# A change to a kernel

A Trainium2 kernel in raw Bass. Each change is traced through the code before it is run; then its result is given, and at the end why.

## The inputs

From the reference program:

~~~python
kernel_name = 'mk_gnn_preln_d1_gnn_r32_480b9d'
_drawn_inputs = setup_inputs
def setup_inputs(seed: int=0):
    np.random.seed(seed)
    _w = jnp.asarray
    def _rec_inputs():
        import jax
        import jax.numpy as jnp
        _gk = jax.random.key(seed)
        x = -0.000202 + 1 * jax.random.normal(jax.random.fold_in(_gk, 1), (50000, 128), jnp.float32)
        src = jax.random.randint(jax.random.fold_in(_gk, 2), (50000,), 0, 50000, jnp.int32)
        dst = jax.random.randint(jax.random.fold_in(_gk, 3), (50000,), 0, 50000, jnp.int32)
        _o = jnp.argsort(dst, stable=True)
        src = src[_o]
        dst = dst[_o]
        edge_type_32 = jax.random.randint(jax.random.fold_in(_gk, 12), (50000,), 0, 32, jnp.int32)
        edge_weight1 = jax.random.uniform(jax.random.fold_in(_gk, 13), (50000, 1), jnp.float32, 0.0, 0.999998)
        return (x, src, dst, edge_type_32, edge_weight1)
    x, src, dst, edge_type_32, edge_weight1 = _rec_inputs()
    def _L0_gnn_setup():
        import jax, jax.numpy as jnp
        import numpy as np
        N, E, D, F, R, B = (50000, 50000, 128, 128, 32, 8)
        key = jax.random.key(seed)
        ks = jax.random.split(key, 9)
        h = jax.random.normal(ks[0], (N, D), dtype=jnp.float32)
        src = jax.random.randint(ks[1], (E,), 0, N, dtype=jnp.int32)
        dst = jax.random.randint(ks[2], (E,), 0, N, dtype=jnp.int32)
        etype = jax.random.randint(ks[3], (E,), 0, R, dtype=jnp.int32)
        norm = jax.random.uniform(ks[4], (E, 1), dtype=jnp.float32)
        weight = jax.random.normal(ks[5], (B, D, F), dtype=jnp.float32) * (2.0 / (D + F)) ** 0.5
        w_comp = jax.random.normal(ks[6], (R, B), dtype=jnp.float32) * (2.0 / (R + B)) ** 0.5
        loop_weight = jax.random.normal(ks[7], (D, F), dtype=jnp.float32) * (2.0 / (D + F)) ** 0.5
        h_bias = jnp.zeros((F,), dtype=jnp.float32)
        return {'h': h, 'src': src, 'dst': dst, 'etype': etype, 'norm': norm, 'weight': weight, 'w_comp': w_comp, 'loop_weight': loop_weight, 'h_bias': h_bias}
    _L0_gnn_all = _L0_gnn_setup()
    _L0_gnn_in = {k: v for k, v in _L0_gnn_all.items() if k in ('weight', 'w_comp', 'loop_weight', 'h_bias')}
    del _L0_gnn_all
    return {'x': x, 'src': src, 'dst': dst, 'edge_type_32': edge_type_32, 'edge_weight1': edge_weight1, 'L0_gnn_weight': _L0_gnn_in['weight'], 'L0_gnn_w_comp': _L0_gnn_in['w_comp'], 'L0_gnn_loop_weight': _L0_gnn_in['loop_weight'], 'L0_gnn_h_bias': _L0_gnn_in['h_bias']}
def setup_inputs(seed=0):
    import zlib
    import numpy as np
    out = dict(_drawn_inputs(seed))
    spreads = {'L0_gnn_h_bias': (0.0, 0.1)}
    factors = {}
    for name, (base, spread) in spreads.items():
        noise = np.random.default_rng([zlib.crc32(name.encode()), seed]).standard_normal(out[name].shape)
        drawn = base * np.exp(spread * noise) if base else spread * noise
        out[name] = jnp.asarray(drawn.astype(out[name].dtype))
    for name, factor in factors.items():
        out[name] = (out[name] * factor).astype(out[name].dtype)
    return out
~~~

## The kernel

This version passes the check below. Parts that the changes do not touch are left out, as marked.

~~~python
from contextlib import ExitStack
import numpy as np
import concourse.bass as bass
from concourse import mybir
ALU = mybir.AluOpType
ACT = mybir.ActivationFunctionType
F32 = mybir.dt.float32
BF16 = mybir.dt.bfloat16
I32 = mybir.dt.int32
AX_X = mybir.AxisListType.X
P = 128
G = 4
RING = 3
EPS = 1e-5
CHUNKS = 2
NRING = 4
LRING = 8
SEG_P = 96
def sweep(eng, count, step, ring=RING, peel=5):
    for g in range(min(peel, count)):
        step(g, g // ring, g % ring)
    rounds = max(0, (count - peel) // ring)
    if rounds:
        with eng.Fori(0, rounds) as i:
            for k in range(peel, peel + ring):
                step(i * ring + k, i + k // ring, k % ring)
    for g in range(peel + ring * rounds, count):
        step(g, g // ring, g % ring)
def hold(eng, passed):
    eng.sem_inc(passed, 1)
def round_before(n, q, k=1, ring=RING):
    return n + (q - k) // ring
def round_after(n, q, ring=RING):
    return n + (q + 1) // ring
def beyond(g, n):
    return isinstance(g, int) and g >= n
def is_before(g, n):
    return isinstance(g, int) and g < n
def build_layer(nc, x, src, dst, etype, norm, weight, w_comp, loop_weight, bias, out):
    N, D = x.shape
    E = src.shape[0]
    R, B = w_comp.shape
    F = loop_weight.shape[1]
    NT = -(-E // P)
    NT = -(-NT // G) * G
    NG = NT // G
    EP = NT * P
    FULL_P, REST = E // NT, E % NT
    NW = -(-N // P)
    LAST = N - (NW - 1) * P
    NGW = -(-NW // G)
    SEG = SEG_P * CHUNKS
    LO = 32
    HI = -(-(NW + 1) // LO)
    DST_PAD = HI * LO * P - 1
    NODE_ROWS = (NW + 1) * P
    DUMMY = EP + NODE_ROWS
    ROWS = DUMMY + P
    C = F + 1
    assert D == P and F == P and R * G == P and 2 * G * P <= 1024 and B == 8
    assert REST > 0 and EP - E <= SEG and NG > RING and NGW > LRING and LRING % NRING == 0
    msgs = nc.dram_tensor("msgs", [ROWS, C], F32, kind="Internal").ap()
    first_row = nc.dram_tensor("first_row", [HI * LO, 1], I32, kind="Internal").ap()
    mode = nc.dram_tensor("mode", [1, 1], I32, kind="Internal").ap()
    ctx = ExitStack()
    with ctx:
        def sb(name, shape, dt=F32):
            return ctx.enter_context(nc.sbuf_tensor(name, shape, dt))
        def psum(name, shape, dt=F32):
            return ctx.enter_context(nc.psum_tensor(name, shape, dt))
        def sem(name):
            return ctx.enter_context(nc.semaphore(name))
# ... lines 73 to 79 left out
        ones = sb("ones", [P, P])
        eps_col = sb("eps_col", [P, 1])
        win_i = sb("win_i", [P, NGW * G], I32)
        win_off = sb("win_off", [P, NGW * G])
# ... lines 84 to 88 left out
        type_f = sb("type_f", [P, NT])
        norm_all = sb("norm_all", [P, NT])
        dst_i = sb("dst_i", [P, NT], I32)
        dst_f = sb("dst_f", [P, NT])
# ... lines 93 to 95 left out
        lo_i = sb("lo_i", [P, NT], I32)
        hi_b = sb("hi_b", [P, NT], BF16)
        lo_b = sb("lo_b", [P, NT], BF16)
        hi_hot = sb("hi_hot", [P, HI, NT], BF16)
        lo_hot = sb("lo_hot", [P, LO, NT], BF16)
        falls = sb("falls", [P, NT])
        bad = sb("bad", [P, 4])
        hist = sb("hist", [HI, LO])
        upto = sb("upto", [HI, LO])
        start = sb("start", [HI, LO])
        start_c = sb("start_c", [HI, LO])
        start_i = sb("start_i", [HI, LO], I32)
        before = sb("before", [HI, 1])
        big = sb("big", [HI, LO])
        row_tab = sb("row_tab", [1, HI * LO], I32)
        mode_f = sb("mode_f", [P, 1])
        mode_i = sb("mode_i", [P, 1], I32)
        xg = sb("xg", [P, RING, G, D])
        stats = sb("stats", [P, RING, G, 6])
        mv = sb("mv", [P, RING, G, 2])
        neg_mean = sb("neg_mean", [P, RING, G])
        std = sb("std", [P, RING, G])
        rstd = sb("rstd", [P, RING, G])
        h = sb("h", [P, RING, G, D])
        hT = sb("hT", [P, RING, G, P])
        idx = sb("idx", [P, RING, G], I32)
        hot = sb("hot", [P, RING, G, R])
        hotT = sb("hotT", [P, RING, P])
        gain = sb("gain", [P, RING, G])
        mix = sb("mix", [P, RING, G, B])
        z = sb("z", [P, RING, 3, F])
        u = sb("u", [P, RING, F])
        sum_a = sb("sum_a", [P, RING, F])
        sum_b = sb("sum_b", [P, RING, F])
        msg = sb("msg", [P, RING, G, C])
        xw = sb("xw", [P, LRING, G, D])
        nstats = sb("nstats", [P, NRING, G, 6])
        nmv = sb("nmv", [P, NRING, G, 2])
        nstd = sb("nstd", [P, NRING, G])
        nrstd = sb("nrstd", [P, NRING, G])
        shift = sb("shift", [P, NRING, G])
        hw = sb("hw", [P, NRING, G, D])
        hwT = sb("hwT", [P, NRING, G, P])
        seg = sb("seg", [P, LRING, G, CHUNKS, C])
        rel = sb("rel", [SEG_P, NRING, G, CHUNKS])
        pick = sb("pick", [P, NRING, G, CHUNKS, P])
        res = sb("res", [P, NRING, G, F])
# ... lines 143 to 148 left out
        cc = sb("cc", [P, 8])
# ... lines 150 to 154 left out
        hwT_ps = [hT_ps[:, :, :], mix_ps[:, :].rearrange("p (t e) -> p t e", t=G)]
        s_cst = sem("s_cst")
        passed = {e: sem(f"passed_{e}") for e in ("sp", "pool", "dve")}
        s_clr = sem("s_clr")
        s_num = sem("s_num")
        s_src = sem("s_src")
        s_ld = sem("s_ld")
        s_wt = sem("s_wt")
        s_con = sem("s_con")
        s_meta = sem("s_meta")
        s_hist = sem("s_hist")
        s_start = sem("s_start")
        s_off = sem("s_off")
        s_tab = sem("s_tab")
        s_idx = sem("s_idx")
        s_gather = [sem(f"s_gather{i}") for i in range(RING * G)]
        s_bn = sem("s_bn")
        s_mean = sem("s_mean")
        s_hot = sem("s_hot")
        s_std = sem("s_std")
        s_small = sem("s_small")
        s_mix = sem("s_mix")
        s_relu = sem("s_relu")
        s_hotT = sem("s_hotT")
        s_hotT_sb = sem("s_hotT_sb")
        s_mix_ps = sem("s_mix_ps")
        s_hT = sem("s_hT")
        s_hT_sb = sem("s_hT_sb")
        s_y_high = sem("s_y_high")
        s_y = sem("s_y")
        s_z_high = sem("s_z_high")
        s_z = sem("s_z")
        s_u = sem("s_u")
        s_a = sem("s_a")
        s_b = sem("s_b")
        s_msg = sem("s_msg")
        s_dcol = sem("s_dcol")
        s_mst = [sem(f"s_mst{q}") for q in range(RING)]
        c_zero = sem("c_zero")
# ... lines 194 to 219 left out
        def edges(a):
            return (a[0:FULL_P * NT].rearrange("(p t) -> p t", t=NT),
                    a[FULL_P * NT:E].rearrange("(p t) -> p t", p=1))
        def load_edges(eng, tile, a, s):
            full, rest = edges(a)
            eng.dma_start(tile[0:FULL_P, :], full).then_inc(s, 16)
            eng.dma_start(tile[FULL_P:FULL_P + 1, 0:REST], rest).then_inc(s, 16)
        msg_rows = msgs[0:EP, :].rearrange("(p t) c -> p (t c)", t=NT)
        start_flat = first_row.rearrange("(a b) c -> a (b c)", b=LO)
        X_WIN = x[0:(NW - 1) * P, :].rearrange("(w p) d -> p w d", p=P)
        OUT_WIN = out[0:(NW - 1) * P, :].rearrange("(w p) d -> p w d", p=P)
        LAST_FULL = NW - 1 - (NGW - 1) * G
        block = ctx.enter_context(nc.Block())
        @block.sync
        def _(sp):
# ... lines 235 to 249 left out
            sp.dma_start(seg[SEG_P:SEG_P + 1, :, :, CHUNKS - 1, 0:F].rearrange("p q j f -> p (q j) f"),
                         bias.rearrange("(a b f) -> a b f", a=1, b=1).to_broadcast([1, LRING * G, F])).then_inc(s_wt, 16)
            def store_messages(g, n, q):
                sp.wait_ge(s_msg, g * G + G)
                hold(sp, passed["sp"])
                sp.wait_ge(s_dcol, g + 1)
                hold(sp, passed["sp"])
                sp.dma_start(msg_rows[:, bass.ds(g * (G * C), G * C)],
                             msg[:, q, :, :].rearrange("p t c -> p (t c)")).then_inc(s_mst[q], 16)
            sweep(sp, NG - 3, store_messages)
            sp.wait_ge(s_start, 1)
            sp.dma_start(start_flat, start_i[:, :]).then_inc(s_tab, 16)
            sp.dma_start(mode, mode_i[0:1, :]).then_inc(s_tab, 16)
            sp.wait_ge(s_tab, 32)
            sp.dma_start(row_tab[:, :], first_row.rearrange("w c -> c w")).then_inc(s_tab, 16)
            for g in range(NG - 3, NG):
                store_messages(g, g // RING, g % RING)
            for q in range(RING):
                sp.wait_ge(s_mst[q], 16 * len(range(q, NG, RING)))
            sp.wait_ge(s_tab, 48)
            with sp.If(sp.value_load(mode, min_val=0, max_val=1) > 0):
                with sp.Fori(0, NW + 2) as w:
                    sp.wait_ge(c_zero, w + 1)
                    hold(sp, passed["sp"])
                    sp.dma_start(msgs[bass.ds(w * P + EP, P), :], cz[:, :]).then_inc(c_zst, 16)
                with sp.Fori(0, NT) as t:
                    sp.dma_start(cm[:, :], msgs[bass.ds(t * P, P), :]).then_inc(c_ld, 16)
                    sp.wait_ge(c_st, t * 16 + 16)
                    hold(sp, passed["sp"])
            def load_windows(g, n, q, full=G, last=0):
                if not is_before(g, LRING):
                    sp.wait_ge(n_res, g - (LRING - 1))
                    hold(sp, passed["sp"])
                windows = full + (last > 0)
                _, rows = nc.values_load_multi_w_load_instructions(
                    row_tab[0:1, bass.ds(g * G, windows)], (mybir.EngineType.SP,), min_val=0, max_val=ROWS - SEG,
                    skip_runtime_bounds_check_because="first_row is clamped to EP - SEG or counts compacted rows")
                for j, row in enumerate(rows):
                    sp.dma_start(seg[0:SEG_P, q, j, :, :].rearrange("p c f -> p (c f)"),
                                 msgs[bass.ds(row, SEG), :].rearrange("(p c) f -> p (c f)", c=CHUNKS)
                                 ).then_inc(n_seg[q], 16)
            sweep(sp, NGW - 1, load_windows, LRING, LRING)
            g = NGW - 1
            load_windows(g, g // LRING, g % LRING, LAST_FULL, LAST)
        @block.gpsimd
        def _(pool):
            nc.gpsimd.memset(src_all[:, :], 0).then_inc(s_clr, 1)
            nc.gpsimd.memset(dst_i[:, :], DST_PAD).then_inc(s_clr, 1)
            nc.gpsimd.memset(next_i[:, :], DST_PAD).then_inc(s_clr, 1)
            nc.gpsimd.memset(type_i[:, :], 0).then_inc(s_clr, 1)
            nc.gpsimd.memset(norm_all[:, :], 0.0).then_inc(s_clr, 1)
            nc.gpsimd.memset(w_mix[:, :], 0.0).then_inc(s_clr, 1)
            nc.gpsimd.iota(iota_i[:, :], [[1, P]], base=0, channel_multiplier=0).then_inc(s_cst, 1)
            nc.gpsimd.iota(part_i[:, :], [[0, 1]], base=0, channel_multiplier=1).then_inc(s_cst, 1)
            nc.gpsimd.iota(win_i[:, :], [[P, NGW * G]], base=0, channel_multiplier=0).then_inc(s_cst, 1)
            pool.wait_ge(s_src, 32)
            def add_pair(t, r):
                pool.wait_ge(s_z, t + 1)
                nc.gpsimd.tensor_tensor(u[:, r, :], z[:, r, 0, :], z[:, r, 1, :], ALU.add).then_inc(s_u, 1)
            def dst_column(g, n, q):
                if not is_before(g, RING):
                    pool.wait_ge(s_mst[q], n * 16)
                nc.gpsimd.tensor_copy(msg[:, q, :, F:C], dst_f[:, bass.ds(g * G, G)].unsqueeze(2)).then_inc(s_dcol, 1)
            def gathers(g, n, q):
                if not beyond(g, NG):
                    if not is_before(g, RING):
                        pool.wait_ge(s_gather[q * G + G - 1], n * 16)
                    nc.gpsimd.tensor_copy(idx[:, q, :], src_all[:, bass.ds(g * G, G)]).then_inc(s_idx, 1)
                    pool.wait_ge(s_idx, g + 1)
                    if not is_before(g, RING):
                        pool.wait_ge(s_relu, g * G - (RING - 1) * G)
                    hold(pool, passed["pool"])
                for j in range(G):
                    if not beyond(g, NG):
                        nc.gpsimd.indirect_dma_start(
                            xg[:, q, j, :], None, x, bass.IndirectOffsetOnAxis(ap=idx[:, q, j:j + 1], axis=0)
                        ).then_inc(s_gather[q * G + j], 16)
                    if not is_before(g, 3):
                        add_pair(g * G + (j - 3 * G), (q * G + j) % RING)
                if not is_before(g, 2):
                    if is_before(g, 3):
                        pool.wait_ge(s_con, 1)
                    dst_column(g - 2, round_before(n, q, 2), (q - 2) % RING)
            sweep(pool, NG, gathers)
            gathers(NG, NG // RING, NG % RING)
            gathers(NG + 1, (NG + 1) // RING, (NG + 1) % RING)
            for t in range((NG - 1) * G, NT):
                add_pair(t, t % RING)
            pool.wait_ge(s_tab, 48)
            with pool.If(pool.value_load(mode, min_val=0, max_val=1) > 0):
                pool.wait_ge(c_zst, (NW + 2) * 16)
                with pool.Fori(0, NT) as t:
                    pool.wait_ge(c_idx, t + 1)
                    hold(pool, passed["pool"])
                    nc.gpsimd.indirect_dma_start(
                        ccur[:, :], None, msgs, bass.IndirectOffsetOnAxis(ap=cidx[:, :], axis=0)).then_inc(c_cur, 16)
                    pool.wait_ge(c_new, t + 1)
                    hold(pool, passed["pool"])
                    nc.gpsimd.indirect_dma_start(
                        msgs, bass.IndirectOffsetOnAxis(ap=cidx[:, :], axis=0), ccur[:, :], None).then_inc(c_st, 16)
                    pool.wait_ge(c_st, t * 16 + 16)
            def store_results(g, q, full=G, last=0):
                r = q % NRING
                pool.wait_ge(n_res, g + 1)
                hold(pool, passed["pool"])
                if full:
                    pool.dma_start(OUT_WIN[:, bass.ds(g * G, full), :], res[:, r, 0:full, :]).then_inc(n_out[r], 16)
                if last:
                    pool.dma_start(out[(NW - 1) * P:N, :], res[0:last, r, full, :]).then_inc(n_out[r], 16)
            def load_x(g, n, q, full=G, last=0):
                if not is_before(g, LRING):
                    store_results(g - LRING, q)
                if full:
                    pool.dma_start(xw[:, q, 0:full, :], X_WIN[:, bass.ds(g * G, full), :]).then_inc(n_x[q], 16)
                if last:
                    pool.dma_start(xw[0:last, q, full, :], x[(NW - 1) * P:N, :]).then_inc(n_x[q], 16)
            sweep(pool, NGW - 1, load_x, LRING, LRING)
            last_g = NGW - 1
            load_x(last_g, last_g // LRING, last_g % LRING, LAST_FULL, LAST)
            for g in range(NGW - LRING, last_g):
                store_results(g, g % NRING)
            store_results(last_g, last_g % NRING, LAST_FULL, LAST)
            for r in range(NRING):
                pool.wait_ge(n_out[r], 16 * (len(range(r, NGW, NRING)) + (r == last_g % NRING and LAST_FULL > 0)))
        @block.scalar
        def _(act):
            def scale_bases(g, q, j):
                t, r = g * G + j, (q * G + j) % RING
                if j == 0:
                    act.wait_ge(s_mix, g + 1)
                if not is_before(g, 1) or j >= RING:
                    act.wait_ge(s_a, g * (2 * G) + 2 * (j - RING + 1))
                act.wait_ge(s_y_high, t + 1)
                nc.scalar.activation(z[:, r, 2, :], y_ps[r][:, B // 2, :], ACT.Copy,
                                     scale=mix[:, q, j, B // 2:B // 2 + 1]).then_inc(s_z_high, 1)
                act.wait_ge(s_y, t + 1)
                for b in range(2):
                    ins = nc.scalar.activation(z[:, r, b, :], y_ps[r][:, b, :], ACT.Copy, scale=mix[:, q, j, b:b + 1])
                ins.then_inc(s_z, 1)
            def step(g, n, q):
                def mixing(j):
                    if not is_before(g, 1):
                        scale_bases(g - 1, (q - 1) % RING, j)
                def normalised(tiles):
                    for j in tiles:
                        nc.scalar.activation(h[:, q, j, :], xg[:, q, j, :], ACT.Relu,
                                             bias=neg_mean[:, q, j:j + 1]).then_inc(s_relu, 1)
                mixing(0)
                act.wait_ge(s_mean, g + 1)
                if not is_before(g, RING):
                    act.wait_ge(s_hT, g - (RING - 1))
                normalised(range(0, G // 2))
                if not is_before(g, RING):
                    act.wait_ge(s_small, g * 2 - (RING - 1) * 2)
                nc.scalar.activation(std[:, q, :], mv[:, q, :, 1], ACT.Sqrt, bias=eps_col[:, 0:1]).then_inc(s_std, 1)
                mixing(1)
                normalised(range(G // 2, G))
                act.wait_ge(s_hotT, g + 1)
                if not is_before(g, RING):
                    act.wait_ge(s_mix_ps, g - (RING - 1))
                nc.scalar.activation(hotT[:, q, :], mix_ps[:, 0:P], ACT.Copy).then_inc(s_hotT_sb, 1)
                mixing(2)
                act.wait_ge(s_hT, g + 1)
                if not is_before(g, RING):
                    act.wait_ge(s_y, g * G - (RING - 1) * G)
                nc.scalar.activation(hT[:, q, :, :], hT_ps[:, :, :], ACT.Copy).then_inc(s_hT_sb, 1)
                mixing(3)
            act.wait_ge(s_con, 1)
            sweep(act, NG, step)
            for j in range(G):
                scale_bases(NG - 1, (NG - 1) % RING, j)
            def window_std(g, q):
                r = q % NRING
                act.wait_ge(n_mv, g + 1)
                nc.scalar.activation(nstd[:, r, :], nmv[:, r, :, 1], ACT.Sqrt, bias=eps_col[:, 0:1]).then_inc(n_std, 1)
            def node_step(g, n, q, ahead=True):
                r = q % NRING
                act.wait_ge(n_shift, g + 1)
                if not is_before(g, NRING):
                    act.wait_ge(n_hT, g - (NRING - 1))
                for j in range(G):
                    ins = nc.scalar.activation(hw[:, r, j, :], xw[:, q, j, :], ACT.Relu, bias=shift[:, r, j:j + 1],
                                               scale=nrstd[:, r, j:j + 1])
                ins.then_inc(n_h, 1)
                if ahead:
                    window_std(g + 1, q + 1)
                act.wait_ge(n_hT, g + 1)
                if not is_before(g, NRING):
                    act.wait_ge(n_y, g - (NRING - 1))
                nc.scalar.activation(hwT[:, r, :, :], hwT_ps[q % 2], ACT.Copy).then_inc(n_hT_sb, 1)
            window_std(0, 0)
            sweep(act, NGW - 1, node_step, LRING, LRING)
            node_step(NGW - 1, (NGW - 1) // LRING, (NGW - 1) % LRING, False)
        @block.tensor
        def _(pe):
            pe.wait_ge(s_meta, 1)
            def count(t, first, last):
                return nc.tensor.matmul(mix_ps[0:HI, 256:256 + LO], hi_hot[:, :, t], lo_hot[:, :, t],
                                        start=first, stop=last)
# ... lines 449 to 452 left out
            def products(g, q, j):
                r = (q * G + j) % RING
                if not is_before(g, 1) or j >= RING:
                    pe.wait_ge(s_a, g * (2 * G) + 2 * (j - RING + 1))
                for b0, done in ((B // 2, s_y_high), (0, s_y)):
                    nc.tensor.matmul(y_ps[r][:, b0:b0 + B // 2, :], hT[:, q, j, :],
                                     w_all[:, b0:b0 + B // 2, :], start=True, stop=True).then_inc(done, 1)
            def step(g, n, q):
                def messages(j):
                    if not is_before(g, 1):
                        if j == 0:
                            pe.wait_ge(s_hT_sb, g)
                        products(g - 1, (q - 1) % RING, j)
                messages(0)
                messages(1)
                pe.wait_ge(s_hot, g + 1)
                if not is_before(g, 1):
                    pe.wait_ge(s_mix, g)
                nc.tensor.transpose(mix_ps[:, 0:P], hot[:, q, :, :].rearrange("p t r -> p (t r)"),
                                    ident[:, :]).then_inc(s_hotT, 1)
                messages(2)
                pe.wait_ge(s_hotT_sb, g + 1)
                nc.tensor.matmul(mix_ps[:, P:P + G * B], hotT[:, q, :], w_mix[:, :],
                                 start=True, stop=True).then_inc(s_mix_ps, 1)
                pe.wait_ge(s_relu, g * G + G)
                for j in range(G):
                    mm = nc.tensor.transpose(hT_ps[:, j, :], h[:, q, j, :], ident[:, :])
                mm.then_inc(s_hT, 1)
                messages(3)
            sweep(pe, NG - 1, step)
            pe.wait_ge(s_meta, 2)
            nc.tensor.matmul(mix_ps[0:HI, 300:301], above[0:HI, 0:HI], upto[:, LO - 1:LO], start=True, stop=True)
            nc.tensor.matmul(mix_ps[:, 302:303], ones[:, :], bad[:, 3:4], start=True, stop=True).then_inc(s_off, 1)
            pe.wait_ge(s_meta, 3)
            step(NG - 1, (NG - 1) // RING, (NG - 1) % RING)
            pe.wait_ge(s_hT_sb, NG)
            for j in range(G):
                products(NG - 1, (NG - 1) % RING, j)
# ... lines 491 to 511 left out
            def node_step(g, n, q):
                pe.wait_ge(n_h, g + 1)
                if not is_before(g, 2):
                    pe.wait_ge(n_hT_sb, g - 1)
                for j in range(G):
                    mm = nc.tensor.transpose(hwT_ps[q % 2][:, j, :], hw[:, q % NRING, j, :], ident[:, :])
                mm.then_inc(n_hT, 1)
                if not is_before(g, 1):
                    window_sums(g - 1, (q - 1) % LRING)
# ... lines 521 to 524 left out
        def _(dve):
# ... lines 526 to 539 left out
            nc.vector.tensor_copy(next_f[:, :], next_i[:, :])
            nc.vector.tensor_copy(dst_f[:, :], dst_i[:, :]).then_inc(s_con, 1)
            def after(ins):
                done[0] += 1
                ins.then_inc(s_num, 1)
            def settle():
                dve.wait_ge(s_num, done[0])
            done = [1]
            nc.vector.tensor_scalar(lo_i[:, :], dst_i[:, :], P.bit_length() - 1, LO - 1,
                                    ALU.logical_shift_right, ALU.bitwise_and)
            after(nc.vector.tensor_scalar(hi_i[:, :], dst_i[:, :], (P * LO).bit_length() - 1, None,
                                          ALU.logical_shift_right))
            settle()
# ... lines 553 to 555 left out
            for v in range(LO):
                nc.vector.tensor_scalar(lo_hot[:, v, :], lo_b[:, :], float(v), None, ALU.is_equal)
            for v in range(HI):
                ins = nc.vector.tensor_scalar(hi_hot[:, v, :], hi_b[:, :], float(v), None, ALU.is_equal)
            ins.then_inc(s_meta, 1)
            dve.wait_ge(s_con, 1)
            nc.vector.tensor_tensor(falls[:, 0:NT - 1], dst_f[:, 0:NT - 1], dst_f[:, 1:NT], ALU.is_gt)
            after(nc.vector.tensor_tensor(falls[:, NT - 1:NT], dst_f[:, NT - 1:NT], next_f[:, :], ALU.is_gt))
            settle()
            after(nc.vector.tensor_reduce(bad[:, 0:1], falls[:, :], AX_X, ALU.max))
            def add(acc, r, c, base, first):
                return nc.vector.scalar_tensor_tensor(out=acc, in0=y_ps[r][:, base, :], scalar=c[:, base:base + 1],
                                                      in1=first, op0=ALU.mult, op1=ALU.add)
            def sum_high(g, q, j, base):
                r, before = (q * G + j) % RING, g * (3 * G) + 3 * j + (base - 5)
                if base == 5:
                    dve.wait_ge(s_z_high, g * G + j + 1)
                    first = z[:, r, 2, :]
                    if not is_before(g, 1) or j >= RING:
                        dve.wait_ge(s_msg, g * G + j - (RING - 1))
                else:
                    dve.wait_ge(s_b, before)
                    first = sum_b[:, r, :]
                add(sum_b[:, r, :], r, mix[:, q, j, :], base, first).then_inc(s_b, 1)
            def sum_low(g, q, j, base):
                r, before = (q * G + j) % RING, g * (2 * G) + 2 * j + (base - 2)
                if base == 2:
                    dve.wait_ge(s_u, g * G + j + 1)
                    first = u[:, r, :]
                else:
                    dve.wait_ge(s_b, g * (3 * G) + 3 * j + 3)
                    dve.wait_ge(s_a, before)
                    first = sum_a[:, r, :]
                add(sum_a[:, r, :], r, mix[:, q, j, :], base, first).then_inc(s_a, 1)
            def message(g, n, q, j):
                r = (q * G + j) % RING
                if j == 0 and not is_before(g, RING):
                    dve.wait_ge(s_mst[q], n * 16)
                dve.wait_ge(s_a, g * (2 * G) + 2 * j + 2)
                nc.vector.tensor_tensor(msg[:, q, j, 0:F], sum_a[:, r, :], sum_b[:, r, :], ALU.add).then_inc(s_msg, 1)
            def tile_slot(g, n, q, j, more):
                now = not is_before(g, 1) and not beyond(g, NG + 1)
                p = g - 1, round_before(n, q), (q - 1) % RING
                b = p if j else (g - 2, round_before(n, q, 2), (q - 2) % RING)
                bj = (j - 1) % G
                past = not is_before(g, 1 if j else 2)
                an, aq = round_after(n, q), (q + 1) % RING
                if now:
                    sum_high(p[0], p[2], j, 5)
                if past:
                    sum_low(b[0], b[2], bj, 2)
                if now:
                    sum_high(p[0], p[2], j, 6)
                if past:
                    sum_low(b[0], b[2], bj, 3)
                if more:
                    dve.wait_ge(s_gather[aq * G + j], an * 16 + 16)
                    if j == 0 and not is_before(g, RING - 1):
                        dve.wait_ge(s_bn, g * (2 * G) - (RING - 2) * (2 * G))
                        dve.wait_ge(s_std, g - (RING - 2))
                        dve.wait_ge(s_relu, g * G - (RING - 2) * G)
                    nc.vector.bn_stats(stats[:, aq, j, :], xg[:, aq, j, :]).then_inc(s_bn, 1)
                if now:
                    sum_high(p[0], p[2], j, 7)
                if more:
                    dve.wait_ge(s_bn, g * (2 * G) + (2 * G + 2 * j + 1))
                if past:
                    message(*b, bj)
                elif more:
                    hold(dve, passed["dve"])
                if more:
                    nc.vector.bn_aggr(mv[:, aq, j, :], stats[:, aq, j, :]).then_inc(s_bn, 1)
            def one_hot(g, q):
                if not is_before(g, RING):
                    dve.wait_ge(s_hotT, g - (RING - 1))
                nc.vector.tensor_tensor(hot[:, q, :, :],
                                        type_f[:, bass.ds(g * G, G)].unsqueeze(2).to_broadcast([P, G, R]),
                                        iota_n[:, 0:R].unsqueeze(1).to_broadcast([P, G, R]),
                                        ALU.is_equal).then_inc(s_hot, 1)
            def means(g, q):
                dve.wait_ge(s_bn, g * (2 * G) + 2 * G)
                nc.vector.tensor_scalar(neg_mean[:, q, :], mv[:, q, :, 0], -1.0, None, ALU.mult).then_inc(s_mean, 1)
            def step(g, n, q):
                more, here = not beyond(g, NG - 1), not beyond(g, NG)
                tile_slot(g, n, q, 0, more)
                tile_slot(g, n, q, 1, more)
                if here:
                    dve.wait_ge(s_std, g + 1)
                    nc.vector.reciprocal(rstd[:, q, :], std[:, q, :]).then_inc(s_small, 1)
                tile_slot(g, n, q, 2, more)
                if here:
                    dve.wait_ge(s_small, g * 2 + 1)
                    nc.vector.tensor_tensor(gain[:, q, :], rstd[:, q, :], norm_all[:, bass.ds(g * G, G)],
                                            ALU.mult).then_inc(s_small, 1)
                    dve.wait_ge(s_small, g * 2 + 2)
                    dve.wait_ge(s_mix_ps, g + 1)
                    nc.vector.tensor_tensor(mix[:, q, :, :],
                                            mix_ps[:, P:P + G * B].rearrange("p (t b) -> p t b", t=G),
                                            gain[:, q, :].unsqueeze(2).to_broadcast([P, G, B]),
                                            ALU.mult).then_inc(s_mix, 1)
                tile_slot(g, n, q, 3, more)
                if more:
                    one_hot(g + 1, (q + 1) % RING)
                    means(g + 1, (q + 1) % RING)
            for j in range(G):
                dve.wait_ge(s_gather[j], 16)
                nc.vector.bn_stats(stats[:, 0, j, :], xg[:, 0, j, :]).then_inc(s_bn, 1)
                dve.wait_ge(s_bn, 2 * j + 1)
                nc.vector.bn_aggr(mv[:, 0, j, :], stats[:, 0, j, :]).then_inc(s_bn, 1)
            one_hot(0, 0)
            means(0, 0)
            sweep(dve, NG - 1, step)
            dve.wait_ge(s_hist, 1)
            after(nc.vector.tensor_copy(hist[:, :], mix_ps[0:HI, 256:256 + LO]))
            settle()
            nc.vector.tensor_tensor_scan(upto[:, :], ones[0:HI, 0:LO], hist[:, :], 0.0, ALU.mult, ALU.add)
            after(nc.vector.tensor_scalar(big[:, :], hist[:, :], float(SEG), None, ALU.is_gt))
            settle()
            after(nc.vector.tensor_reduce(bad[0:HI, 1:2], big[:, :], AX_X, ALU.max))
            settle()
            nc.vector.tensor_tensor(bad[:, 3:4], bad[:, 0:1], bad[:, 1:2], ALU.add).then_inc(s_meta, 1)
            dve.wait_ge(s_off, 1)
            after(nc.vector.tensor_copy(before[:, :], mix_ps[0:HI, 300:301]))
            nc.vector.tensor_scalar(mode_f[:, :], mix_ps[:, 302:303], 0.5, None, ALU.is_gt).then_inc(s_meta, 1)
            nc.vector.tensor_scalar(big[:, :], part_f[0:HI, 0:1].to_broadcast([HI, LO]), float(LO * P), float(EP),
                                    ALU.mult, ALU.add)
            settle()
            after(nc.vector.scalar_tensor_tensor(out=start[:, :], in0=upto[:, :], scalar=before[:, 0:1],
                                                 in1=hist[:, :], op0=ALU.add, op1=ALU.subtract))
            settle()
            nc.vector.tensor_scalar(start_c[:, :], start[:, :], float(EP - SEG), None, ALU.min)
            after(nc.vector.scalar_tensor_tensor(out=hist[:, :], in0=iota_n[0:HI, 0:LO], scalar=float(P),
                                                 in1=big[:, :], op0=ALU.mult, op1=ALU.add))
            settle()
            after(nc.vector.tensor_tensor(upto[:, :], hist[:, :], start_c[:, :], ALU.subtract))
            settle()
            nc.vector.tensor_copy(mode_i[:, :], mode_f[:, :])
            nc.vector.scalar_tensor_tensor(out=start_i[:, :], in0=upto[:, :], scalar=mode_f[0:HI, 0:1],
                                           in1=start_c[:, :], op0=ALU.mult, op1=ALU.add).then_inc(s_start, 1)
            step(NG - 1, (NG - 1) // RING, (NG - 1) % RING)
            step(NG, NG // RING, NG % RING)
            last = NG - 1, (NG - 1) // RING, (NG - 1) % RING
            sum_low(last[0], last[2], G - 1, 2)
            sum_low(last[0], last[2], G - 1, 3)
            message(*last, G - 1)
            dve.wait_ge(s_tab, 48)
            with dve.If(dve.value_load(mode, min_val=0, max_val=1) > 0):
                nc.vector.memset(cz[:, 0:F], 0.0)
                nc.vector.tensor_scalar(cz[:, F:C], part_f[:, :], -float(P), None, ALU.add).then_inc(c_own, 1)
                with dve.Fori(0, NW + 2) as w:
                    dve.wait_ge(c_own, w + 1)
                    nc.vector.tensor_scalar(cz[:, F:C], cz[:, F:C], float(P), None, ALU.add).then_inc(c_own, 1)
                    dve.wait_ge(c_own, w + 2)
                    nc.vector.tensor_copy(cc[:, 7:8], cz[:, F:C]).then_inc(c_zero, 1)
                    dve.wait_ge(c_zst, w * 16 + 16)
                    hold(dve, passed["dve"])
                with dve.Fori(0, NT) as t:
                    tile_dst = cm[:, F:C]
                    dve.wait_ge(c_ld, t * 16 + 16)
                    nc.vector.tensor_scalar(cdst[:, :], ones[:, :], tile_dst, None, ALU.mult).then_inc(c_dst, 1)
                    dve.wait_ge(c_row, t + 1)
                    nc.vector.tensor_scalar(ceq[:, :], hT_ps[:, 0, :], tile_dst, None, ALU.is_equal).then_inc(c_v, 1)
                    nc.vector.tensor_scalar(cc[:, 1:2], tile_dst, N - 0.5, None, ALU.is_gt).then_inc(c_v, 1)
                    nc.vector.scalar_tensor_tensor(out=cc[:, 3:4], in0=part_f[:, :], scalar=float(DUMMY - EP),
                                                   in1=tile_dst, op0=ALU.add, op1=ALU.subtract).then_inc(c_v, 1)
                    dve.wait_ge(c_v, t * 7 + 3)
                    nc.vector.tensor_tensor(cwork[:, :], ceq[:, :], below[:, :], ALU.mult).then_inc(c_v, 1)
                    dve.wait_ge(c_v, t * 7 + 4)
                    nc.vector.tensor_reduce(cc[:, 0:1], cwork[:, :], AX_X, ALU.add).then_inc(c_v, 1)
# ... lines 725 to 727 left out
                    dve.wait_ge(c_v, t * 7 + 6)
                    nc.vector.tensor_tensor(cc[:, 4:5], cc[:, 2:3], cc[:, 3:4], ALU.mult).then_inc(c_v, 1)
                    dve.wait_ge(c_v, t * 7 + 7)
                    nc.vector.scalar_tensor_tensor(out=cidx[:, :], in0=tile_dst, scalar=float(EP), in1=cc[:, 4:5],
# ... lines 732 to 735 left out
            def window_stats(g, n, q, windows, x_loads):
# ... lines 737 to 759 left out
                dve.wait_ge(n_std, g + 1)
                nc.vector.reciprocal(nrstd[:, r, :], nstd[:, r, :]).then_inc(n_rstd, 1)
            def window_shift(g, q):
                r = q % NRING
                dve.wait_ge(n_rstd, g + 1)
                nc.vector.scalar_tensor_tensor(out=shift[:, r, :], in0=nmv[:, r, :, 0], scalar=-1.0,
                                               in1=nrstd[:, r, :], op0=ALU.mult, op1=ALU.mult).then_inc(n_shift, 1)
            def results(g, n, q, windows=G):
                r = q % NRING
                dve.wait_ge(n_y, g + 1)
                if not is_before(g, NRING):
                    dve.wait_ge(n_out[r], n * (16 * LRING // NRING) + 16 * (q // NRING))
                nc.vector.scalar_tensor_tensor(out=res[:, r, 0:windows, :], in0=win_ps[r][:, 0:windows, :], scalar=0.0,
                                               in1=xw[:, q, 0:windows, :], op0=ALU.max,
                                               op1=ALU.add).then_inc(n_res, 1)
            def node_step(g, n, q, windows=G, x_loads=1):
                ahead_q = (q + 1) % LRING
                window_stats(g + 1, round_after(n, q, LRING), ahead_q, windows, x_loads)
                if not is_before(g, 2):
                    results(g - 2, round_before(n, q, 2, LRING), (q - 2) % LRING)
                window_shift(g + 1, ahead_q)
# ... lines 781 to 789 left out
_INS = ["x", "src", "dst", "edge_type_32", "edge_weight1", "L0_gnn_weight", "L0_gnn_w_comp", "L0_gnn_loop_weight",
        "L0_gnn_h_bias"]
def kernel(**inputs):
# ... lines 793 to 796 left out
    for name in _INS:
        a = np.ascontiguousarray(inputs[name])
        arrays[name] = a
        args.append(nc.dram_tensor(name, a.shape, mybir.dt.from_np(a.dtype), kind="ExternalInput").ap())
    args.append(nc.dram_tensor("out", inputs["x"].shape, F32, kind="ExternalOutput").ap())
# ... lines 802 to 805 left out
~~~

## The check

Each version is built for the chip and then run in the instruction-level simulator with its race detector on. The run must end, and the outputs must be finite and agree with the reference within bounds. A version can fail by a data race, a semaphore race, a deadlock, NaN or inf, wrong values, a read of memory that it has not written, or a refusal by the build. The simulator fills memory that was never written with NaN and refuses most reads of bytes that still belong to an earlier tile. The race detector takes semaphore waits and drains, with what follows from them, as order. Queue order serves between TensorE's matmuls and transposes, except in the row-tile case below; on another engine it does not order a compute instruction's write after an earlier compute instruction's read, whatever the distance. It also counts as data races, when nothing orders them, two engines on one PSUM bank and 32-partition quadrant, reads included; two matmuls from different row tiles of one tiling mode into one bank and quadrant; and two Pool instructions in which different Q7 cores both read or both write the same 16 partitions, the cores being counted from each operand's start partition. A wait on an engine's compute instruction covers its earlier compute instructions. Most reads of SBUF or PSUM bytes last written under another tensor's name are refused, padding included.

## Change 1, to the kernel above

~~~diff
--- before.py
+++ after.py
@@ -13,6 +13,7 @@
 RING = 3
 EPS = 1e-5
 CHUNKS = 2
+DV = 2
 NRING = 4
 LRING = 8
 SEG_P = 96
@@ -111,11 +112,11 @@
         mode_f = sb("mode_f", [P, 1])
         mode_i = sb("mode_i", [P, 1], I32)
         xg = sb("xg", [P, RING, G, D])
-        stats = sb("stats", [P, RING, G, 6])
-        mv = sb("mv", [P, RING, G, 2])
+        stats = sb("stats", [P, RING, DV, 6])
+        mv = sb("mv", [P, RING, DV, 2])
+        squares = sb("squares", [P, RING, G - DV])
         neg_mean = sb("neg_mean", [P, RING, G])
         std = sb("std", [P, RING, G])
-        rstd = sb("rstd", [P, RING, G])
         h = sb("h", [P, RING, G, D])
         hT = sb("hT", [P, RING, G, P])
         idx = sb("idx", [P, RING, G], I32)
@@ -170,9 +171,11 @@
         s_gather = [sem(f"s_gather{i}") for i in range(RING * G)]
         s_bn = sem("s_bn")
         s_mean = sem("s_mean")
+        s_mean_act = sem("s_mean_act")
+        s_squares = sem("s_squares")
         s_hot = sem("s_hot")
         s_std = sem("s_std")
-        s_small = sem("s_small")
+        s_gain = sem("s_gain")
         s_mix = sem("s_mix")
         s_relu = sem("s_relu")
         s_hotT = sem("s_hotT")
@@ -310,6 +313,14 @@
                 if not is_before(g, RING):
                     pool.wait_ge(s_mst[q], n * 16)
                 nc.gpsimd.tensor_copy(msg[:, q, :, F:C], dst_f[:, bass.ds(g * G, G)].unsqueeze(2)).then_inc(s_dcol, 1)
+            def gains(g, n, q):
+                if is_before(g, 1):
+                    pool.wait_ge(s_con, 1)
+                pool.wait_ge(s_std, g + 1)
+                if not is_before(g, RING):
+                    pool.wait_ge(s_mix, g - (RING - 1))
+                nc.gpsimd.tensor_tensor(gain[:, q, :], norm_all[:, bass.ds(g * G, G)], std[:, q, :],
+                                        ALU.divide).then_inc(s_gain, 1)
             def gathers(g, n, q):
                 if not beyond(g, NG):
                     if not is_before(g, RING):
@@ -326,6 +337,8 @@
                         ).then_inc(s_gather[q * G + j], 16)
                     if not is_before(g, 3):
                         add_pair(g * G + (j - 3 * G), (q * G + j) % RING)
+                    if j == 0 and not is_before(g, 2):
+                        gains(g - 2, round_before(n, q, 2), (q - 2) % RING)
                 if not is_before(g, 2):
                     if is_before(g, 3):
                         pool.wait_ge(s_con, 1)
@@ -386,6 +399,19 @@
                 for b in range(2):
                     ins = nc.scalar.activation(z[:, r, b, :], y_ps[r][:, b, :], ACT.Copy, scale=mix[:, q, j, b:b + 1])
                 ins.then_inc(s_z, 1)
+            def group_stats(g, n, q):
+                if not is_before(g, RING):
+                    act.wait_ge(s_hT, g - (RING - 1))
+                    act.wait_ge(s_std, g - (RING - 1))
+                    act.wait_ge(s_relu, g * G - (RING - 1) * G)
+                for j in range(DV, G):
+                    act.wait_ge(s_gather[q * G + j], n * 16 + 16)
+                    nc.scalar.activation(h[:, q, j, :], xg[:, q, j, :], ACT.Copy, scale=-1.0 / D,
+                                         accum_out=neg_mean[:, q, j:j + 1]).then_inc(s_mean_act, 1)
+                for j in range(DV, G):
+                    act.wait_ge(s_mean_act, g * (G - DV) + (j - DV + 1))
+                    nc.scalar.activation(h[:, q, j, :], xg[:, q, j, :], ACT.Square, bias=neg_mean[:, q, j:j + 1],
+                                         accum_out=squares[:, q, j - DV:j - DV + 1]).then_inc(s_squares, 1)
             def step(g, n, q):
                 def mixing(j):
                     if not is_before(g, 1):
@@ -396,12 +422,15 @@
                                              bias=neg_mean[:, q, j:j + 1]).then_inc(s_relu, 1)
                 mixing(0)
                 act.wait_ge(s_mean, g + 1)
+                act.wait_ge(s_squares, (g + 1) * (G - DV))
                 if not is_before(g, RING):
                     act.wait_ge(s_hT, g - (RING - 1))
                 normalised(range(0, G // 2))
                 if not is_before(g, RING):
-                    act.wait_ge(s_small, g * 2 - (RING - 1) * 2)
-                nc.scalar.activation(std[:, q, :], mv[:, q, :, 1], ACT.Sqrt, bias=eps_col[:, 0:1]).then_inc(s_std, 1)
+                    act.wait_ge(s_gain, g - (RING - 1))
+                nc.scalar.activation(std[:, q, 0:DV], mv[:, q, :, 1], ACT.Sqrt, bias=eps_col[:, 0:1])
+                nc.scalar.activation(std[:, q, DV:G], squares[:, q, :], ACT.Sqrt, bias=eps_col[:, 0:1],
+                                     scale=1.0 / D).then_inc(s_std, 1)
                 mixing(1)
                 normalised(range(G // 2, G))
                 act.wait_ge(s_hotT, g + 1)
@@ -413,9 +442,13 @@
                 if not is_before(g, RING):
                     act.wait_ge(s_y, g * G - (RING - 1) * G)
                 nc.scalar.activation(hT[:, q, :, :], hT_ps[:, :, :], ACT.Copy).then_inc(s_hT_sb, 1)
+                if not beyond(g, NG - 1):
+                    group_stats(g + 1, round_after(n, q), (q + 1) % RING)
                 mixing(3)
             act.wait_ge(s_con, 1)
-            sweep(act, NG, step)
+            group_stats(0, 0, 0)
+            sweep(act, NG - 1, step)
+            step(NG - 1, (NG - 1) // RING, (NG - 1) % RING)
             for j in range(G):
                 scale_bases(NG - 1, (NG - 1) % RING, j)
             def window_std(g, q):
@@ -611,14 +644,14 @@
                 if more:
                     dve.wait_ge(s_gather[aq * G + j], an * 16 + 16)
                     if j == 0 and not is_before(g, RING - 1):
-                        dve.wait_ge(s_bn, g * (2 * G) - (RING - 2) * (2 * G))
+                        dve.wait_ge(s_bn, g * (2 * DV) - (RING - 2) * (2 * DV))
                         dve.wait_ge(s_std, g - (RING - 2))
                         dve.wait_ge(s_relu, g * G - (RING - 2) * G)
                     nc.vector.bn_stats(stats[:, aq, j, :], xg[:, aq, j, :]).then_inc(s_bn, 1)
                 if now:
                     sum_high(p[0], p[2], j, 7)
                 if more:
-                    dve.wait_ge(s_bn, g * (2 * G) + (2 * G + 2 * j + 1))
+                    dve.wait_ge(s_bn, g * (2 * DV) + (2 * DV + 2 * j + 1))
                 if past:
                     message(*b, bj)
                 elif more:
@@ -633,31 +666,26 @@
                                         iota_n[:, 0:R].unsqueeze(1).to_broadcast([P, G, R]),
                                         ALU.is_equal).then_inc(s_hot, 1)
             def means(g, q):
-                dve.wait_ge(s_bn, g * (2 * G) + 2 * G)
-                nc.vector.tensor_scalar(neg_mean[:, q, :], mv[:, q, :, 0], -1.0, None, ALU.mult).then_inc(s_mean, 1)
+                dve.wait_ge(s_bn, g * (2 * DV) + 2 * DV)
+                nc.vector.tensor_scalar(neg_mean[:, q, 0:DV], mv[:, q, :, 0], -1.0, None, ALU.mult).then_inc(s_mean, 1)
             def step(g, n, q):
                 more, here = not beyond(g, NG - 1), not beyond(g, NG)
                 tile_slot(g, n, q, 0, more)
                 tile_slot(g, n, q, 1, more)
+                if more:
+                    means(g + 1, (q + 1) % RING)
+                tile_slot(g, n, q, 2, False)
                 if here:
-                    dve.wait_ge(s_std, g + 1)
-                    nc.vector.reciprocal(rstd[:, q, :], std[:, q, :]).then_inc(s_small, 1)
-                tile_slot(g, n, q, 2, more)
-                if here:
-                    dve.wait_ge(s_small, g * 2 + 1)
-                    nc.vector.tensor_tensor(gain[:, q, :], rstd[:, q, :], norm_all[:, bass.ds(g * G, G)],
-                                            ALU.mult).then_inc(s_small, 1)
-                    dve.wait_ge(s_small, g * 2 + 2)
+                    dve.wait_ge(s_gain, g + 1)
                     dve.wait_ge(s_mix_ps, g + 1)
                     nc.vector.tensor_tensor(mix[:, q, :, :],
                                             mix_ps[:, P:P + G * B].rearrange("p (t b) -> p t b", t=G),
                                             gain[:, q, :].unsqueeze(2).to_broadcast([P, G, B]),
                                             ALU.mult).then_inc(s_mix, 1)
-                tile_slot(g, n, q, 3, more)
+                tile_slot(g, n, q, 3, False)
                 if more:
                     one_hot(g + 1, (q + 1) % RING)
-                    means(g + 1, (q + 1) % RING)
-            for j in range(G):
+            for j in range(DV):
                 dve.wait_ge(s_gather[j], 16)
                 nc.vector.bn_stats(stats[:, 0, j, :], xg[:, 0, j, :]).then_inc(s_bn, 1)
                 dve.wait_ge(s_bn, 2 * j + 1)
~~~

### Trace

1. The diff, hunk by hunk.
- `DV = 2`; `stats` and `mv` shrink to two tiles per ring slot, `squares` [P, 3, 2] is new, `rstd` goes.
- Semaphores `s_mean_act`, `s_squares` and `s_gain` come in; `s_small` goes.
- Pool gains `gains`, which reads `norm_all` and `std` and writes `gain`. It is called in `gathers(g)` after the first add, for group g-2.
- ACT gains `group_stats` for tiles 2 and 3: writes `h`, `neg_mean[2:4]`, `squares`. `std` comes from two Sqrts.
- ACT's sweep runs to NG-1 with the last step peeled.
- DVE: `s_bn` constants change to `2 * DV`, `means` moves before slot 2, slots 2 and 3 pass `False`, reciprocal and gain product go.

2. Sizes. E=50000 gives NT=391, rounded to 392, so NG=98. Per partition `stats` falls from 288 to 144 bytes, `mv` from 96 to 48, `rstd` (48) goes and `squares` adds 24. Space shrinks.

3. Do the `s_bn` counts fit? The prologue does j=0,1 and makes 4 increments. Step g, slot j, does group g+1, whose base is 4(g+1). The wait before `bn_aggr` is 4g+4+2j+1: at g=0, 5 and 7; at g=50, 205 and 207. `means(g + 1)` waits 4(g+1)+4, the total after both aggregates. The ring wait at g=2 is 8-4=4, group 0 complete, and slot aq=(2+1)%3=0 is group 0's. All exact.

4. Who fills `neg_mean`? DVE writes columns 0:2 and ACT columns 2:4 through `accum_out`. Copy with scale -1/D sums to -mean. Square with that bias sums (x-mean)², and `scale=1.0 / D` plus eps under Sqrt gives the same population deviation as `bn_aggr`. Operands are [P,1] biases and SBUF tensors, legal for ScalarE, which the Trainium skill gives an accumulator output (ScalarE: Activation LUTs). Shapes agree: `mv[:, q, :, 1]` is [P,2] into `std[:, q, 0:DV]`, `squares[:, q, :]` is [P,2] into `std[:, q, DV:G]`.

5. Same-engine order on ACT. Copy j=2 and j=3 of group g raise `s_mean_act` to 2g+1 and 2g+2. Square waits `g * (G - DV) + (j - DV + 1)`, again 2g+1 and 2g+2. That orders both the bias read and the second write of `h[:, q, j, :]`. Relu then overwrites `h` after `s_squares` reaches 2(g+1), which also covers the second Sqrt's read of `squares`. Closed.

6. Ring reuse by `group_stats(3)`, called in step 2. It waits `s_hT` 1 (PE read group 0's `h`), `s_std` 1 (Sqrt read `squares`), and `s_relu` 12-8=4 (all relus of group 0 read `neg_mean`). In the loop g is an expression, `is_before` is false and the waits stay. DVE's write of `neg_mean[0:2]` for group 3 follows slot 0's `s_relu` wait 8-4=4 in the same step, and slot 0 still passes `more`. The overwritten `mv` is protected by `s_std` 1; only the second Sqrt increments, but that wait covers the first.

7. Are gathered tiles seen before use? ACT waits `s_gather[q * G + j]` at n*16+16 for j=2,3. For j=0,1 DVE waits and `s_mean` carries it to the relu. Group g+3's gathers into the same slot wait `s_relu` for all four tiles of group g, behind both DVE's and ACT's statistics. So neither `xg` nor the gather counts are raced. With `round_after(n, q)`, step 2 gives n=1, q=0, wait 32: group 3's second use. Correct.

8. `gain` and `std`. `gains(g)` waits `s_std` g+1, then for g≥3 `s_mix` g-2, after which DVE has read gain of g-3. ACT overwrites `std` after `s_gain` g-2, so Pool has read g-3. DVE waits `s_gain` g+1 before mix. All three cycles close.

9. Which orders left with the removed `s_std` wait on DVE? Mix of group g overwrites what ACT read as scales for g-3. DVE now waits `s_gain` g+1, whose Pool instruction waited `s_std` g+1, which comes after ACT's work on g-3 and g-2. The order survives transitively. DVE's own reads of that old mix are passed by the `s_a` waits of `message` and the `s_b` waits of `sum_low`.

10. Does Pool see `norm_all` loaded? `gains(0)` waits `s_con` 1. The increment follows DVE lines partly left out, where loads are awaited; the printed lines show neither the norm load nor its wait. DVE previously read `norm_all` with no printed wait of its own, so an earlier one must be in the unseen part, most naturally before `s_con`. The memset is Pool's own; whether the load waits on it is unseen. Left open as a small doubt.

11. Is there a cycle? In `gathers(g)` Pool issues gather 0, add_pair 4(g-3), then waits for `s_std` g-1, and only then issues gathers 1 to 3 of group g. Std of g-2 is in ACT step g-2, after scale_bases(g-3,0), which needs mix g-3, from gains(g-3), in `gathers(g-1)`. It also needs `s_mean` g-1 (DVE step g-3) and `s_squares` (ACT step g-3), both dependent on group g-2's gathers. Nothing needs the later gathers of g.

12. The other direction: ACT step g runs `group_stats(g + 1)` before mixing(3), so waits for gather 3 of g+1. Before that gather Pool needs add_pair 4(g-2)+2, whose `s_z` comes in ACT step g-1, and `s_std` g, also step g-1. DVE step g slot 1 needs gather (g+1,1), behind the same std. `dst_column(g-2)` needs the store of g-5, whose last message is DVE step g-3. No loop.

13. First trip: ACT `group_stats(0)` needs only gathers 2 and 3 of group 0. `gathers(2)` runs `gains(0)` after `s_std` 1, and DVE step 0 then makes mix. `gathers(3)` waits `s_relu` 4, met in ACT step 0, then tile 0's `s_z` in ACT step 1. A middle trip, Pool g=50: `gains(48)` waits `s_std` 49 and `s_mix` 46, both free.

14. Last trips: `gathers(98)` does gains(96), enough for DVE's sweep to finish step 96, release `s_meta` 3 and let PE run step 97. `gathers(99)` does gains(97) after tile 384's `s_z` from ACT step 97. SP's store of group 94 is inside its sweep of 95, as `dst_column(97)` needs. ACT step 97 skips `group_stats`. 98 gains, 98 uses.

15. Pool legality. `gains` has SBUF operands only, all starting at partition 0, so each core keeps its own 16 partitions. The Trainium skill does not say whether GpSimd's tensor_tensor takes divide; its elementwise path computes in fp32. PSUM: `mix_ps` is still read by DVE after `s_mix_ps`, and the next transpose waits `s_mix`, so no bank overlap is added.

16. Weighing. No fault is found. The riskiest new accesses are Pool's read of `norm_all` behind `pool.wait_ge(s_con, 1)` and the shared `h` scratch, closed by `act.wait_ge(s_hT, g - (RING - 1))` and the `s_mean_act` and `s_squares` waits. Left over are the unseen norm wait and divide on Pool. The forecast is a pass.

Verdict before the run: it passes the check (chance of passing: 77 in 100).

### Result

The version was refused by the build.

~~~text
AssertionError: tensor_tensor on nc.gpsimd: divide with in0 dt.float32, in1 dt.float32 and out dt.float32 has no Pool-engine datapath: with a floating-point out the Pool engine runs only pow, or add, subtract and mult on floating-point inputs (neuron-cc: NCC_IBIR766 "the Pool engine only supports pow/add/subtract/mult for float TensorTensor", or NCC_IXCG966 / NCC_IXCG083 when in0 is a 32- or 64-bit integer); use nc.vector.tensor_tensor
  line 346, in _: sweep(pool, NG, gathers)
  line 22, in sweep: step(g, g // ring, g % ring)
  line 341, in gathers: gains(g - 2, round_before(n, q, 2), (q - 2) % RING)
  line 322, in gains: nc.gpsimd.tensor_tensor(gain[:, q, :], norm_all[:, bass.ds(g * G, G)], std[:, q, :],
~~~

## Trying a fix

Step 15 left open whether the Pool takes divide. The message settles it for `nc.gpsimd.tensor_tensor` in `gains`: float32 divide has no Pool datapath, mult has. A reciprocal must supply `rstd`; DVE formed it before, so the product can stay on Pool.

~~~diff
--- before.py
+++ after.py
@@ -118,4 +118,5 @@
         neg_mean = sb("neg_mean", [P, RING, G])
         std = sb("std", [P, RING, G])
+        rstd = sb("rstd", [P, RING, G])
         h = sb("h", [P, RING, G, D])
         hT = sb("hT", [P, RING, G, P])
@@ -176,4 +177,5 @@
         s_hot = sem("s_hot")
         s_std = sem("s_std")
+        s_rstd = sem("s_rstd")
         s_gain = sem("s_gain")
         s_mix = sem("s_mix")
@@ -317,9 +319,9 @@
                 if is_before(g, 1):
                     pool.wait_ge(s_con, 1)
-                pool.wait_ge(s_std, g + 1)
+                pool.wait_ge(s_rstd, g + 1)
                 if not is_before(g, RING):
                     pool.wait_ge(s_mix, g - (RING - 1))
-                nc.gpsimd.tensor_tensor(gain[:, q, :], norm_all[:, bass.ds(g * G, G)], std[:, q, :],
-                                        ALU.divide).then_inc(s_gain, 1)
+                nc.gpsimd.tensor_tensor(gain[:, q, :], norm_all[:, bass.ds(g * G, G)], rstd[:, q, :],
+                                        ALU.mult).then_inc(s_gain, 1)
             def gathers(g, n, q):
                 if not beyond(g, NG):
@@ -675,4 +677,7 @@
                 if more:
                     means(g + 1, (q + 1) % RING)
+                if here:
+                    dve.wait_ge(s_std, g + 1)
+                    nc.vector.reciprocal(rstd[:, q, :], std[:, q, :]).then_inc(s_rstd, 1)
                 tile_slot(g, n, q, 2, False)
                 if here:
~~~

Pool now runs a legal float mult. DVE's `s_gain` wait of step g-1 protects the reuse of `rstd`, and ACT's `s_gain` wait still covers the read of `std`. The new risk is a cycle: slot 1 needs tile 0's add, which Pool issues before `gains`, and the reciprocal precedes slot 2, so none is found. `rstd` costs 48 bytes. A fault hidden in the new ACT statistics remains possible, but a pass is likely. Chance of passing: 84 in 100.

The patched version passed the check.

The run confirms that the build accepts the product on Pool and that the check finds no race, deadlock or wrong value; the patched version was not run on a chip. The patch cures the fault for the check. It gives up one part of the change: the reciprocal, its wait on `s_std` and the buffer `rstd` return to DVE. The printed Pool code shows no other divide to mend.

## Why change 1 failed

The rule comes from the build's message: for a `tensor_tensor` with a floating-point output, the Pool engine runs only pow, or add, subtract and mult on floating-point inputs. The choice of ALU operation decides the case, and no wait or operand shape could make it legal.

Before the change, DVE took `nc.vector.reciprocal(rstd[:, q, :], std[:, q, :])` and then an `ALU.mult` with `norm_all`, so no float division was asked of Pool.

On a chip. The build refuses this version, so no program exists and nothing reaches a chip.

The trace in hindsight. Step 15 reached the deciding operation, divide on Pool, but settled nothing about it, and step 16 listed it as left over while forecasting a pass. Step 16's "No fault is found" treated an open question as if it were legal.

The printed code held a warning: the earlier kernel took `nc.vector.reciprocal` and then a product on DVE, and its printed Pool arithmetic was an `ALU.add`. That shows divide was a new kind of operation for that engine. It does not prove a refusal, which needs the message's rule.

Step 3's "The prologue does j=0,1 and makes 4 increments" and its other counts hold on recount. Step 10's doubt about `s_con` was not what failed. The orders argued in steps 5 to 14 were not run in the failing version, since the build stopped first. The patched version keeps the new ACT statistics and passed with them, but it gives Pool a wait on `s_rstd` and DVE its wait on `s_std` again, so steps 8, 9 and 11 to 14 were not tested as they stand.

To carry over. When a change moves arithmetic onto the Pool engine, check the ALU operation against that engine's list for the operand dtypes: by this message, a float `tensor_tensor` there may be pow, add, subtract or mult, and not divide.
